# A change to a kernel

A Trainium2 kernel in Tile for eight cores. Each change is traced through the code before it is run; then its result is given, and at the end why.

## The inputs

From the reference program:

~~~python
kernel_name = 'mk_early_fusion_d1_tok_img1024_r4_dc9029'
~~~

The reference program's inputs, by name, type and shape, before any split over the cores:

~~~text
x: bfloat16 [32, 3, 96, 96]
txt: bfloat16 [32, 77, 256]
L0_tok_Wp: bfloat16 [768, 256]
L0_tok_bp: bfloat16 [256]
L0_tok_ln1_g: bfloat16 [768]
L0_tok_ln1_b: bfloat16 [768]
L0_tok_ln2_g: bfloat16 [256]
L0_tok_ln2_b: bfloat16 [256]
L0_attn_Wq: bfloat16 [256, 256]
L0_attn_Wk: bfloat16 [256, 256]
L0_attn_Wv: bfloat16 [256, 256]
L0_attn_Wproj: bfloat16 [256, 256]
L0_attn_lq1: bfloat16 [16]
L0_attn_lk1: bfloat16 [16]
L0_attn_lq2: bfloat16 [16]
L0_attn_lk2: bfloat16 [16]
L0_ffn_w_gate: bfloat16 [704, 256]
L0_ffn_w_up: bfloat16 [704, 256]
L0_ffn_w_down: bfloat16 [256, 704]
~~~

## The kernel

This version passes the check below. Lines that stand in the diff are not repeated here, as marked.

~~~python
import math
from contextlib import ExitStack
import ml_dtypes
import numpy as np
import concourse.tile as tile
from concourse import mybir
F32 = mybir.dt.float32
BF = mybir.dt.bfloat16
F16 = mybir.dt.float16
U16 = mybir.dt.uint16
A = mybir.AluOpType
AF = mybir.ActivationFunctionType
AX = mybir.AxisListType
NB = 4
NI = 36
NX = 77
T = NI + NX
D = 256
FF = 704
EPS = 1e-5
LI = 0.8 - 0.6 * math.exp(-0.3 * 4)
RMS_EPS = float(np.finfo(np.float32).eps)
GROUPS = [list(range(8))]
NEG = -30000.0
RND = float(1.5 * 2**23 * 512)
def input_shard_spec():
    ax = ("core_a", "core_b", "hbm")
    return {
        "x": (ax, None, None, None),
        "txt": (ax, None, None),
        "L0_ffn_w_gate": (ax, None),
        "L0_ffn_w_up": (ax, None),
        "L0_ffn_w_down": (ax, None),
    }
def _consts():
    P = 128
    ident = np.eye(P, dtype=np.float32)
    perm = np.zeros((P, P), np.float32)
    for j in range(P):
        perm[(j // 16) * 16 + (j % 16 + 8) % 16, j] = 1.0
    center = ident.copy()
    for h in range(4):
        center[32 * h : 32 * h + 32, 32 * h : 32 * h + 32] -= 1.0 / 32
    k = np.arange(P)
    maskn = np.where(k[None, :] > k[:, None], NEG, 0.0)[:, :T]
    maskt = np.where(k[:, None] > k[None, :], NEG, 0.0)[:, :T]
    inv = (1.0 / 10000.0 ** (np.arange(0, 16, 2, dtype=np.float32) / 16)).astype(np.float32)
    t = np.arange(T, dtype=np.float32)
    fr = np.outer(t, inv)
    ct = np.zeros((P, T), np.float32)
    st = np.zeros((P, T), np.float32)
# ... lines 52 to 58 stand in the diff
    exp_ = np.zeros((P, 4 * P), np.float32)
# ... lines 60 to 139 stand in the diff
        KK = [cp.tile([128, 2, 2, 128], BF, name=f"KK{p}") for p in range(2)]
        PT = [cp.tile([128, 16, 128], BF, name=f"PT{p}") for p in range(2)]
        for t_ in QM:
            G.memset(t_[:].rearrange("p a b c t -> p (a b c) t")[:, :, T:128], 0.0)
        for t_ in KK:
            G.memset(t_[:].rearrange("p a b t -> p (a b) t")[:, :, T:128], 0.0)
        for t_ in PT:
            G.memset(t_[:, :, T:128], 0.0)
        VA = cp.tile([128, NB, 8, 33], BF, name="VA")
# ... lines 149 to 164 stand in the diff
        V.tensor_reduce(ls[:, 0:2], lp[:], AX.X, A.add)
# ... lines 166 to 266 stand in the diff
            s14 = pool.tile([128, nb], F32, name="s14" + sfx)
            V.tensor_scalar(s14[:P_], am[:P_], 16384.0 / 6.0, 1e-12 * 16384.0, A.mult, A.max)
# ... lines 269 to 461 stand in the diff
~~~

## The check

Each version is built for the chip and then run in the instruction-level simulator with its race detector on. The run must end, and the outputs must be finite and agree with the reference within bounds. A version can fail by a data race, a semaphore race, a deadlock, NaN or inf, wrong values, a read of memory that it has not written, or a refusal by the build. The simulator fills memory that was never written with NaN and refuses most reads of bytes that still belong to an earlier tile. Tile gives a tile its slot at its first write; tiles of one tag take their slots in the order in which the code first writes them, while other ready work may be reordered; a deadlock over slots is found when the kernel is built.

## Change 1, to the kernel above

~~~diff
--- before.py
+++ after.py
@@ -52,7 +52,7 @@
     for p in range(P):
         d = p % 16
         ct[p] = np.cos(fr[:, d % 8])
-        st[p] = np.sin(fr[:, d % 8]) * (1.0 if d < 8 else -1.0)
+        st[p] = np.sin(fr[:, d % 8]) * (-1.0 if d < 8 else 1.0)
     blk = np.zeros((P, 32), np.float32)
     for p in range(P):
         blk[p, (p // 16) * 4 : (p // 16) * 4 + 4] = 1.0
@@ -60,80 +60,90 @@
     for i in range(4):
         for hh in range(8):
             exp_[32 * i + 4 * hh, 128 * i + 16 * hh : 128 * i + 16 * hh + 16] = 1.0
-    bf = np.concatenate([ident, perm, center, maskn, maskt, ct, st, blk, exp_], 1)
+    parts = [("center", center), ("perm", perm), ("blk", blk), ("ct", ct), ("st", st), ("exp", exp_), ("maskn", maskn), ("maskt", maskt)]
+    bf = np.concatenate([a for _, a in parts], 1)
     offs = {}
     o = 0
-    for n, a in [("ident", ident), ("perm", perm), ("center", center), ("maskn", maskn), ("maskt", maskt), ("ct", ct), ("st", st), ("blk", blk), ("exp", exp_)]:
+    for n, a in parts:
         offs[n] = (o, a.shape[1])
         o += a.shape[1]
-    f = np.zeros((P, 16), np.float32)
-    f[:, 0] = ((k // 16) % 2 == 0).astype(np.float32)
-    f[:, 1] = ((k // 16) % 2 == 1).astype(np.float32)
-    for h in range(6):
-        f[16 * h : 16 * h + 16, 2 + h] = 1.0
-    f[:, 8] = EPS
-    f[:, 9] = RMS_EPS
-    f[:, 10] = 0.0
-    return bf.astype(ml_dtypes.bfloat16), offs, f
+    f = np.zeros((P, 8), np.float32)
+    f[:, 0] = (k // 16) % 2 == 0
+    f[:, 1] = (k // 16) % 2 == 1
+    f[:, 2] = EPS
+    f[:, 3] = RMS_EPS
+    return ident.astype(ml_dtypes.bfloat16), bf.astype(ml_dtypes.bfloat16), offs, f
 def kernel(tc: tile.TileContext, ins: dict, outs: list) -> None:
     nc = tc.nc
     V, G, S, PE, SP = nc.vector, nc.gpsimd, nc.scalar, nc.tensor, nc.sync
     out = outs[0]
-    bfc, offs, fc = _consts()
+    idc, bfc, offs, fc = _consts()
+    c_id = nc.inline_tensor(idc, name="c_id")
     c_bf = nc.inline_tensor(bfc, name="c_bf")
     c_f = nc.inline_tensor(fc, name="c_f")
     with ExitStack() as st:
         cp = st.enter_context(tc.sbuf_pool(name="cp", bufs=1))
-        wp = st.enter_context(tc.sbuf_pool(name="wp", bufs=2))
+        wp = st.enter_context(tc.sbuf_pool(name="wp", bufs=3))
         ps = st.enter_context(tc.psum_pool(name="ps", bufs=2))
-        def bank(tag):
-            return ps.tile([128, 512], F32, name="pt_" + tag, tag=tag)
-        def bankb(tag):
-            return ps.tile([128, 1024], BF, name="pb_" + tag, tag=tag)
+        def bank2():
+            return ps.tile([128, 2, 512], F32, name="pa", tag="a", bufs=3)
+        def bank():
+            return ps.tile([128, 512], F32, name="pf", tag="b", bufs=2)
+        def bankb():
+            return ps.tile([128, 1024], BF, name="pb", tag="b", bufs=2)
         S.preload_act_table_set("natural_log_exp_and_others")
-        xn = cp.tile([96, 3, NB, 96], BF, name="xn")
-        for c, e in zip(range(3), (SP, S, SP)):
-            e.dma_start(out=xn[:, c], in_=ins["x"][:, c].rearrange("b y w -> y b w"))
-        cb = cp.tile([128, bfc.shape[1]], BF, name="cb")
-        S.dma_start(out=cb[:], in_=c_bf[:, :])
-        cf = cp.tile([128, 16], F32, name="cf")
-        SP.dma_start(out=cf[:], in_=c_f[:, :])
-        wpt = cp.tile([48, 16, D], BF, name="wpt")
-        for c in range(3):
-            SP.dma_start(out=wpt[16 * c : 16 * c + 16], in_=ins["L0_tok_Wp"].rearrange("(a q c) e -> c q a e", q=16, c=3)[c])
-        gb = cp.tile([48, 2, 16], BF, name="gb")
-        for c in range(3):
-            G.dma_start(out=gb[16 * c : 16 * c + 16, 0], in_=ins["L0_tok_ln1_g"].rearrange("(a q c) -> c q a", q=16, c=3)[c])
-        for c in range(3):
-            G.dma_start(out=gb[16 * c : 16 * c + 16, 1], in_=ins["L0_tok_ln1_b"].rearrange("(a q c) -> c q a", q=16, c=3)[c])
+        ident = cp.tile([128, 128], BF, name="ident")
+        S.dma_start(out=ident[:], in_=c_id[:, :])
+        xn = cp.tile([96, NB, 3, 96], BF, name="xn")
+        for i in range(2):
+            SP.dma_start(out=xn[:, 2 * i : 2 * i + 2].rearrange("y b c w -> y (b c) w"), in_=ins["x"][2 * i : 2 * i + 2].rearrange("b c y w -> y (b c) w"))
+        gb = cp.tile([128, 2, 16], BF, name="gb")
+        V.memset(gb[:], 0.0)
+        wpt = cp.tile([128, 16, D], BF, name="wpt")
+        for o in (0, 64):
+            S.dma_start(out=gb[o : o + 48, 0], in_=ins["L0_tok_ln1_g"].rearrange("(a r) -> r a", r=48))
+            SP.dma_start(out=wpt[o : o + 48], in_=ins["L0_tok_Wp"].rearrange("(a r) e -> r a e", r=48))
+        cf = cp.tile([128, 8], F32, name="cf")
+        S.dma_start(out=cf[:], in_=c_f[:, :])
+        G.dma_start(out=gb[0:48, 1], in_=ins["L0_tok_ln1_b"].rearrange("(a r) -> r a", r=48))
         bp = cp.tile([128, 2], BF, name="bp")
         G.dma_start(out=bp[:], in_=ins["L0_tok_bp"].rearrange("(h p) -> p h", p=128))
+        wn = cp.tile([128, 4, 2, D], BF, name="wn")
+        wnames = ["L0_attn_Wq", "L0_attn_Wk", "L0_attn_Wv", "L0_attn_Wproj"]
+        for i in range(2):
+            S.dma_start(out=wn[:, i], in_=ins[wnames[i]].rearrange("(o p) i -> p o i", p=128))
         H = cp.tile([128, NB, D], BF, name="H")
-        S.dma_start(out=H[NI:T], in_=ins["txt"].rearrange("b t d -> t b d"))
+        SP.dma_start(out=H[NI:T], in_=ins["txt"].rearrange("b t d -> t b d"))
+        cb = cp.tile([128, bfc.shape[1]], BF, name="cb")
+        SP.dma_start(out=cb[:], in_=c_bf[:, :])
         g2 = cp.tile([128, 2, D], BF, name="g2")
         S.dma_start(out=g2[:, 0], in_=ins["L0_tok_ln2_g"][:].partition_broadcast(128))
         S.dma_start(out=g2[:, 1], in_=ins["L0_tok_ln2_b"][:].partition_broadcast(128))
+        for i in range(2, 4):
+            SP.dma_start(out=wn[:, i], in_=ins[wnames[i]].rearrange("(o p) i -> p o i", p=128))
         wf = cp.tile([128, 768], BF, name="wf")
         G.memset(wf[:], 0.0)
         SP.dma_start(out=wf[0:88, 0:256], in_=ins["L0_ffn_w_gate"][:, :])
         SP.dma_start(out=wf[0:88, 256:512], in_=ins["L0_ffn_w_up"][:, :])
         SP.dma_start(out=wf[96:128, 0:704], in_=ins["L0_ffn_w_down"][:, :])
-        wn = cp.tile([128, 4, 2, D], BF, name="wn")
-        for i, n in enumerate(["L0_attn_Wq", "L0_attn_Wk", "L0_attn_Wv", "L0_attn_Wproj"]):
-            (S, SP)[i % 2].dma_start(out=wn[:, i], in_=ins[n].rearrange("(o p) i -> p o i", p=128))
         lt = cp.tile([128, 4, 16], BF, name="lt")
         for i, n in enumerate(["L0_attn_lq1", "L0_attn_lk1", "L0_attn_lq2", "L0_attn_lk2"]):
             G.dma_start(out=lt[:, i], in_=ins[n][:].partition_broadcast(128))
         def cst(n):
             o, w = offs[n]
             return cb[:, o : o + w]
-        ident, perm, center, maskn, maskt, ct, stt_, blk, expm = [cst(n) for n in ("ident", "perm", "center", "maskn", "maskt", "ct", "st", "blk", "exp")]
-        m0, m1, hind = cf[:, 0:1], cf[:, 1:2], cf[:, 2:8]
-        eps_c, rms_c = cf[:, 8:9], cf[:, 9:10]
-        ones_f = cp.tile([96, 128], F32, name="ones_f")
-        G.memset(ones_f[:], 1.0 / 768)
-        ones_b = cp.tile([48, 1], BF, name="ones_b")
-        G.memset(ones_b[:], 1.0)
+        center, perm, blk, ctab, stab, expm, maskn, maskt = [cst(n) for n in ("center", "perm", "blk", "ct", "st", "exp", "maskn", "maskt")]
+        m01 = [cf[:, 0:1], cf[:, 1:2]]
+        eps_c, rms_c = cf[:, 2:3], cf[:, 3:4]
+        xp = cp.tile([96, 24, 64], BF, name="xp")
+        V.memset(xp[:, :, 48:64], 0.0)
+        warm = cp.tile([128, 512], BF, name="warm")
+        V.memset(warm[:], 0.0)
+        ones = cp.tile([128, 128], BF, name="ones")
+        V.memset(ones[:], 1.0)
+        pw_ = bank()
+        for _ in range(9):
+            PE.matmul(pw_[:], warm[:, 0:128], warm[:], start=True, stop=True)
         XT = cp.tile([128, 2, NB, 128], BF, name="XT")
         G.memset(XT[:].rearrange("p a b t -> p (a b) t")[:, :, T:128], 0.0)
         QM = [cp.tile([128, 2, 2, 2, 128], BF, name=f"QM{p}") for p in range(2)]
@@ -149,16 +159,177 @@
         G.memset(VA[:].rearrange("p b h d -> p (b h) d")[:, :, 32:33], 1.0)
         OT = [cp.tile([128, 2, 128], BF, name=f"OT{p}") for p in range(2)]
         HQT = [cp.tile([128, 6, 128], BF, name=f"HQT{p}") for p in range(2)]
-        for t_ in OT + HQT:
+        XQ = [cp.tile([128, 2, 128], BF, name=f"XQ{b}") for b in range(NB)]
+        for t_ in OT + HQT + XQ:
             G.memset(t_[:, :, T:128], 0.0)
+        HQ = [cp.tile([128, 768], BF, name=f"HQ{p}") for p in range(2)]
+        for t_ in HQ:
+            G.memset(t_[:, 704:768], 0.0)
         yT = cp.tile([128, 2, 176], BF, name="yT")
         G.memset(yT[:, :, 144:176], 0.0)
+        sd = cp.tile([128, 176], BF, name="sd")
+        G.memset(sd[:, 144:176], 0.0)
         def rsqrt(out_, in_, eps_ap=None, scale=1.0, tmp=None):
             if eps_ap is None:
                 S.activation(tmp, in_, AF.Ln, scale=scale)
             else:
                 S.activation(tmp, in_, AF.Ln, bias=eps_ap, scale=scale)
             return S.activation(out_, tmp, AF.Exp, scale=-0.5)
+        TXg = cp.tile([128, 12, 96], BF, name="TXg")
+        TXr = cp.tile([128, 12, 96], BF, name="TXr")
+        TXq = cp.tile([128, 12, 96], BF, name="TXq")
+        for i in range(2):
+            for b in (2 * i, 2 * i + 1):
+                o_ = xp[:, 6 * b : 6 * b + 6, 0:48].rearrange("y w (q c) -> y w q c", c=3)
+                i_ = xn[:, b].rearrange("y c (w q) -> y w q c", q=16)
+                (V.tensor_copy if b % 2 == 0 else S.copy)(o_, i_)
+            pb = bankb()
+            for k in range(6):
+                t_ = 12 * i + 2 * k
+                PE.transpose(pb[:, k * 96 : k * 96 + 96], xp[:, t_ : t_ + 2].rearrange("y t r -> y (t r)"), ident[0:96, 0:96])
+            pv_ = pb[:, 0:576].rearrange("p (n a) -> p n a", a=16)
+            dv = lambda x_: x_[:, 6 * i : 6 * i + 6].rearrange("p t (h a) -> p (t h) a", a=16)
+            V.tensor_tensor(dv(TXg), pv_, gb[:, 0:1].to_broadcast([128, 36, 16]), A.mult)
+            S.activation(dv(TXq), pv_, AF.Square)
+            S.copy(dv(TXr), pv_)
+        pcs = bank()
+        for h in range(2):
+            for a in range(16):
+                PE.matmul(pcs[:, 2 * h : 2 * h + 2], wpt[0:48, a, h * 128 : h * 128 + 128], gb[0:48, :, a], start=(a == 0), stop=(a == 15))
+        pcv = pcs[:, 0:4].rearrange("p (h s) -> p s h", s=2)
+        ncs = cp.tile([128, 2], F32, name="ncs")
+        V.tensor_scalar(ncs[:], pcv[:, 0], -1.0 / 768, None, A.mult)
+        bpf = cp.tile([128, 2], F32, name="bpf")
+        V.tensor_tensor(bpf[:], pcv[:, 1], bp[:], A.add)
+        def tokv(x_, w, a):
+            return x_[64 * w : 64 * w + 48].rearrange("p (b w) (h a) -> p a b h w", b=NB, a=16)[:, a]
+        pst = bank2()
+        for s, x_ in enumerate((TXr, TXq)):
+            for a in range(16):
+                for w in range(2):
+                    PE.matmul(pst[:, w, s * 72 : s * 72 + 72], ones[64 * w : 64 * w + 48], tokv(x_, w, a), start=(a == 0), stop=(a == 15), tile_position=(64 * w, 0))
+        py = bank2()
+        for h in range(2):
+            for a in range(16):
+                for w in range(2):
+                    PE.matmul(py[:, w, h * 72 : h * 72 + 72], wpt[64 * w : 64 * w + 48, a, h * 128 : h * 128 + 128], tokv(TXg, w, a), start=(a == 0), stop=(a == 15), tile_position=(64 * w, 0))
+        musq = wp.tile([128, 2, 72], F32, name="musq", bufs=1)
+        S.activation(musq[:], pst[:, :, 0:72], AF.Square, scale=1.0 / 768)
+        varb = wp.tile([128, 2, 72], F32, name="varb", bufs=1)
+        V.scalar_tensor_tensor(varb[:], pst[:, :, 72:144], 1.0 / 768, musq[:], A.mult, A.subtract)
+        lnt = wp.tile([128, 2, 72], F32, name="lnt", bufs=1)
+        S.activation(lnt[:], varb[:], AF.Ln, bias=eps_c)
+        sdv = sd[:, 0:144].rearrange("p (n w) -> p w n", w=2)
+        S.activation(sdv, lnt[:], AF.Exp, scale=0.5)
+        mus = wp.tile([128, 2, 72], F32, name="mus", bufs=1)
+        S.copy(mus[:], pst[:, :, 0:72])
+        ya = wp.tile([128, 2, 2, 72], F32, name="ya", bufs=1)
+        for h in range(2):
+            V.scalar_tensor_tensor(ya[:, h], mus[:], ncs[:, h : h + 1], py[:, :, h * 72 : h * 72 + 72], A.mult, A.add)
+        for h in range(2):
+            V.scalar_tensor_tensor(yT[:, h, 0:144].rearrange("p (n w) -> p w n", w=2), sdv, bpf[:, h : h + 1], ya[:, h], A.mult, A.add)
+        psd = bank()
+        pyt = bankb()
+        for b in range(NB):
+            o = 64 * (b % 2)
+            PE.matmul(psd[o : o + 64, b // 2 : b // 2 + 1], sd[:, b * 36 : b * 36 + 64], ident[:, 0:1], start=True, stop=True)
+        for b in range(NB):
+            o = 64 * (b % 2)
+            for h in range(2):
+                c0 = (b // 2) * 256 + h * 128
+                PE.transpose(pyt[o : o + 64, c0 : c0 + 128], yT[:, h, b * 36 : b * 36 + 64], ident[:])
+        sdc = wp.tile([128, 2], F32, name="sdc", bufs=1)
+        V.tensor_copy(sdc[:], psd[:, 0:2])
+        e2 = wp.tile([128, 2], F32, name="e2", bufs=1)
+        V.scalar_tensor_tensor(e2[:], sdc[:], EPS, sdc[:], A.mult, A.mult)
+        bst = wp.tile([128, 2, 6], F32, name="bst", bufs=1)
+        bmv = wp.tile([128, 2, 2], F32, name="bmv", bufs=1)
+        brs = wp.tile([128, 3, 2], F32, name="brs", bufs=1)
+        for p in range(2):
+            V.bn_stats(bst[:, p], pyt[:, p * 256 : p * 256 + 256])
+            V.bn_aggr(bmv[:, p], bst[:, p])
+        V.tensor_tensor(brs[:, 2], bmv[:, :, 1], e2[:], A.add)
+        rsqrt(brs[:, 0], brs[:, 2], None, 1.0, brs[:, 1])
+        z = wp.tile([128, 2, D], BF, name="z", bufs=1)
+        zg = wp.tile([128, 2, D], BF, name="zg", bufs=1)
+        for p in range(2):
+            V.tensor_scalar(z[:, p], pyt[:, p * 256 : p * 256 + 256], bmv[:, p, 0:1], brs[:, 0, p : p + 1], A.subtract, A.mult)
+            V.tensor_tensor(zg[:, p], z[:, p], g2[:, 0], A.mult)
+            for b in (2 * p, 2 * p + 1):
+                o = 64 * (b % 2)
+                V.tensor_tensor(H[0:NI, b], zg[o : o + NI, p], g2[o : o + NI, 1], A.add)
+        WQK = cp.tile([128, 2, 2, D], BF, name="WQK")
+        WVP = cp.tile([128, 2, 2, D], BF, name="WVP")
+        for w in range(4):
+            pb = bank()
+            for ib in range(2):
+                for ob in range(2):
+                    PE.matmul(pb[:, ib * 256 + ob * 128 : ib * 256 + ob * 128 + 128], wn[:, w, ob, ib * 128 : ib * 128 + 128], center if w == 2 else ident[:], start=True, stop=True)
+            dst = WQK[:, w] if w < 2 else WVP[:, w - 2]
+            S.copy(dst.rearrange("p a b -> p (a b)"), pb[:])
+        ct8 = cp.tile([128, 8, T], BF, name="ct8")
+        st8 = cp.tile([128, 8, T], BF, name="st8")
+        G.tensor_copy(ct8[:], ctab.unsqueeze(1).to_broadcast([128, 8, T]))
+        G.tensor_copy(st8[:], stab.unsqueeze(1).to_broadcast([128, 8, T]))
+        def front(p):
+            s6 = wp.tile([128, 2, 6], F32, name="s6h")
+            mv = wp.tile([128, 2, 2], F32, name="mvh")
+            r2 = wp.tile([128, 2, 2], F32, name="r2h")
+            for i in range(2):
+                V.bn_stats(s6[:T, i], H[:T, 2 * p + i])
+                V.bn_aggr(mv[:T, i], s6[:T, i])
+            rsqrt(r2[:T, 0], mv[:T, :, 1], eps_c[:T], 1.0, r2[:T, 1])
+            hn = wp.tile([128, 2, D], BF, name="hn")
+            pb = bankb()
+            pbv = pb[:, 0:512].rearrange("p (a b t) -> p a b t", a=2, b=2)
+            for i in range(2):
+                V.tensor_scalar(hn[:T, i], H[:T, 2 * p + i], mv[:T, i, 0:1], r2[:T, 0, i : i + 1], A.subtract, A.mult)
+                for kk in range(2):
+                    PE.transpose(pbv[:, kk, i, 0:T], hn[:T, i, kk * 128 : kk * 128 + 128], ident[:T, :T])
+            S.copy(XT[:, :, 2 * p : 2 * p + 2, 0:T], pbv[:, :, :, 0:T])
+        def vproj(p):
+            pv = bank()
+            for i in range(2):
+                for kk in range(2):
+                    PE.matmul(pv[:, i * 256 : i * 256 + 256], XT[:, kk, 2 * p + i, :], WVP[:, 0, kk], start=(kk == 0), stop=(kk == 1))
+            S.copy(VA[:T, 2 * p : 2 * p + 2, :, 0:32], pv[:T].rearrange("p (b h d) -> p b h d", b=2, h=8))
+        def qk(p):
+            pr = bank2()
+            for w in range(2):
+                for g in range(2):
+                    for kk in range(2):
+                        PE.matmul(pr[:, w, g * 226 : g * 226 + 226], WQK[:, w, kk, g * 128 : g * 128 + 128], XT[:, kk, 2 * p : 2 * p + 2, 0:T], start=(kk == 0), stop=(kk == 1))
+            sqq = wp.tile([128, 2, 452], BF, name="sqq", bufs=2)
+            S.activation(sqq[:], pr[:, :, 0:452], AF.Square)
+            pss = bank()
+            for i in range(4):
+                PE.matmul(pss[32 * i : 32 * i + 32, 0:226], blk, sqq[:, i // 2, (i % 2) * 226 : (i % 2) * 226 + 226], start=True, stop=True)
+            lnq = wp.tile([128, 226], F32, name="lnq", bufs=2)
+            rsq = wp.tile([128, 226], BF, name="rsq", bufs=2)
+            rsqrt(rsq[:], pss[:, 0:226], rms_c, 1.0 / 16, lnq[:])
+            pr_s = wp.tile([128, 2, 452], BF, name="pr_s", bufs=2)
+            S.copy(pr_s[:], pr[:, :, 0:452])
+            pe_ = bank2()
+            for i in range(4):
+                PE.matmul(pe_[:, i // 2, (i % 2) * 226 : (i % 2) * 226 + 226], expm[:, 128 * i : 128 * i + 128], rsq[:], start=True, stop=True)
+            qn = wp.tile([128, 8, T], BF, name="qn", bufs=2)
+            V.tensor_tensor(qn[:].rearrange("p (w a) t -> p w (a t)", w=2), pr_s[:], pe_[:, :, 0:452], A.mult)
+            t1 = wp.tile([128, 8, T], BF, name="t1", bufs=2)
+            V.tensor_tensor(t1[:], qn[:], ct8[:], A.mult)
+            t2 = wp.tile([128, 8, T], BF, name="t2", bufs=2)
+            V.tensor_tensor(t2[:], qn[:], st8[:], A.mult)
+            ro = bank2()
+            for w in range(2):
+                PE.matmul(ro[:, w, 0:452], ident[:], t1[:, 4 * w : 4 * w + 4], start=True, stop=False)
+                PE.matmul(ro[:, w, 0:452], perm, t2[:, 4 * w : 4 * w + 4], start=False, stop=True)
+            rov = ro[:, :, 0:452].rearrange("p w (g b t) -> p w g b t", g=2, b=2)
+            for u in range(2):
+                S.activation(QM[p][:, :, :, u, 0:T], rov[:, 0], AF.Copy, scale=m01[u])
+            V.tensor_copy(KK[p][:, :, :, 0:T], rov[:, 1])
+        for p in range(2):
+            front(p)
+            qk(p)
+            vproj(p)
         lp = wp.tile([128, 2, 16], F32, name="lp", bufs=1)
         V.tensor_tensor(lp[:], lt[:, 0:4:2], lt[:, 1:4:2], A.mult)
         ls = cp.tile([128, 4], F32, name="ls")
@@ -166,101 +337,7 @@
         S.activation(ls[:, 2:4], ls[:, 0:2], AF.Exp)
         nlam = cp.tile([128, 1], F32, name="nlam")
         V.tensor_scalar(nlam[:], ls[:, 3:4], ls[:, 2:3], -LI, A.subtract, A.add)
-        xp = cp.tile([96, 24, 3, 16], BF, name="xp")
-        V.tensor_copy(xp[:].rearrange("y t c q -> y c t q"), xn[:].rearrange("y c b (w q) -> y c (b w) q", q=16))
-        TX = cp.tile([48, 24, 96], BF, name="TX")
-        for r in range(3):
-            pb = bankb("tp")
-            for i in range(8):
-                t_ = r * 8 + i
-                src = xp[:, t_].rearrange("y c q -> y (c q)")
-                PE.transpose(pb[0:48, i * 96 : i * 96 + 96], src, ident[0:96, 0:96])
-            S.copy(TX[:, r * 8 : r * 8 + 8], pb[0:48, 0:768].rearrange("p (a b) -> p a b", a=8))
-        xsq = wp.tile([96, 24, 48], F32, name="xsq", bufs=1)
-        S.activation(xsq[:], xp[:].rearrange("y t c q -> y t (c q)"), AF.Square)
-        sxx = cp.tile([96, 2, 24], F32, name="sxx")
-        V.tensor_reduce(sxx[:, 0], xp[:].rearrange("y t c q -> y t (c q)"), AX.X, A.add)
-        V.tensor_reduce(sxx[:, 1], xsq[:], AX.X, A.add)
-        sxe = cp.tile([96, 8, 6, 6], F32, name="sxe")
-        V.tensor_tensor(
-            sxe[:],
-            sxx[:].rearrange("p s (b w) -> p (s b) w", w=6).unsqueeze(2).to_broadcast([96, 8, 6, 6]),
-            hind[0:96].unsqueeze(1).unsqueeze(3).to_broadcast([96, 8, 6, 6]),
-            A.mult,
-        )
-        pst = bank("mm")
-        PE.matmul(pst[:, 0:288], ones_f[:], sxe[:].rearrange("p a b c -> p (a b c)"), start=True, stop=True)
-        mub = cp.tile([128, 144], F32, name="mub")
-        V.tensor_copy(mub[:], pst[:, 0:144])
-        musq = wp.tile([128, 144], F32, name="musq", bufs=1)
-        S.activation(musq[:], pst[:, 0:144], AF.Square)
-        varb = wp.tile([128, 144], F32, name="varb", bufs=1)
-        V.tensor_tensor(varb[:], pst[:, 144:288], musq[:], A.subtract)
-        rstb = cp.tile([128, 144], F32, name="rstb")
-        lnt = wp.tile([128, 144], F32, name="lnt", bufs=1)
-        rsqrt(rstb[:], varb[:], eps_c, 1.0, lnt[:])
-        gf = cp.tile([48, 16], F32, name="gf")
-        V.tensor_copy(gf[:], gb[:, 0])
-        wg = cp.tile([48, 16, D], BF, name="wg")
-        for a in range(16):
-            V.tensor_scalar(wg[:, a], wpt[:, a], gf[:, a : a + 1], None, A.mult)
-        pcs = bank("mm")
-        for h in range(2):
-            for a in range(16):
-                PE.matmul(pcs[:, h : h + 1], wg[:, a, h * 128 : h * 128 + 128], ones_b[:], start=(a == 0), stop=(a == 15))
-            for a in range(16):
-                PE.matmul(pcs[:, 2 + h : 3 + h], wpt[:, a, h * 128 : h * 128 + 128], gb[:, 1, a : a + 1], start=(a == 0), stop=(a == 15))
-        ncs = cp.tile([128, 2], F32, name="ncs")
-        V.tensor_scalar(ncs[:], pcs[:, 0:2], -1.0, None, A.mult)
-        bpf = cp.tile([128, 2], F32, name="bpf")
-        V.tensor_tensor(bpf[:], pcs[:, 2:4], bp[:], A.add)
-        py = bank("mm")
-        TXv = TX[:].rearrange("p (b w) (h a) -> p a b h w", b=NB, a=16)
-        for h in range(2):
-            for a in range(16):
-                PE.matmul(py[:, h * 144 : h * 144 + 144], wg[:, a, h * 128 : h * 128 + 128], TXv[:, a], start=(a == 0), stop=(a == 15))
-        ya = wp.tile([128, 2, 144], F32, name="ya", bufs=1)
-        for h in range(2):
-            V.scalar_tensor_tensor(ya[:, h], mub[:], ncs[:, h : h + 1], py[:, h * 144 : h * 144 + 144], A.mult, A.add)
-        yb = wp.tile([128, 2, 144], F32, name="yb", bufs=1)
-        V.tensor_tensor(yb[:], ya[:], rstb[:].unsqueeze(1).to_broadcast([128, 2, 144]), A.mult)
-        for h in range(2):
-            S.activation(yT[:, h, 0:144], yb[:, h], AF.Identity, bias=bpf[:, h : h + 1])
-        pyt = bankb("tp")
-        for b in range(NB):
-            o = 64 * (b % 2)
-            for h in range(2):
-                PE.transpose(pyt[o : o + 64, (b // 2) * 256 + h * 128 : (b // 2) * 256 + h * 128 + 128], yT[:, h, b * 36 : b * 36 + 64], ident)
-        bst = wp.tile([128, 2, 6], F32, name="bst", bufs=1)
-        bmv = wp.tile([128, 2, 2], F32, name="bmv", bufs=1)
-        brs = wp.tile([128, 2, 2], F32, name="brs", bufs=1)
-        for p in range(2):
-            V.bn_stats(bst[:, p], pyt[:, p * 256 : p * 256 + 256])
-            V.bn_aggr(bmv[:, p], bst[:, p])
-        rsqrt(brs[:, 0], bmv[:, :, 1], eps_c, 1.0, brs[:, 1])
-        z = wp.tile([128, 2, D], BF, name="z", bufs=1)
-        for p in range(2):
-            V.tensor_scalar(z[:, p], pyt[:, p * 256 : p * 256 + 256], bmv[:, p, 0:1], brs[:, 0, p : p + 1], A.subtract, A.mult)
-        zg = wp.tile([128, 2, D], BF, name="zg", bufs=1)
-        V.tensor_tensor(zg[:], z[:], g2[:, 0:1].to_broadcast([128, 2, D]), A.mult)
-        for b in range(NB):
-            o = 64 * (b % 2)
-            V.tensor_tensor(H[0:NI, b], zg[o : o + NI, b // 2], g2[o : o + NI, 1], A.add)
-        WQK = cp.tile([128, 2, 2, 2, 2, 128], BF, name="WQK")
-        for w in range(2):
-            for ib in range(2):
-                pb = bank("mm")
-                for ob in range(2):
-                    PE.matmul(pb[:, ob * 256 : ob * 256 + 256], wn[:, w, ob, ib * 128 : ib * 128 + 128], cb[:, 0:256], start=True, stop=True)
-                S.copy(WQK[:, w, ib].rearrange("p a b c -> p (a b c)"), pb[:])
-        WVP = cp.tile([128, 2, 2, D], BF, name="WVP")
-        for w in range(2):
-            pb = bank("mm")
-            for ib in range(2):
-                for ob in range(2):
-                    PE.matmul(pb[:, ib * 256 + ob * 128 : ib * 256 + ob * 128 + 128], wn[:, 2 + w, ob, ib * 128 : ib * 128 + 128], center if w == 0 else ident, start=True, stop=True)
-            S.copy(WVP[:, w].rearrange("p a b -> p (a b)"), pb[:])
-        def quant(dst, src, n, P_, pool, sfx, mul_eng):
+        def quant(dst, src, n, P_, pool, sfx, xf_eng):
             nb = n // 16
             am = pool.tile([128, nb], F32, name="am" + sfx)
             V.tensor_reduce(am[:P_], src.rearrange("p (a b) -> p a b", b=16), AX.X, A.max, apply_absolute_value=True)
@@ -269,193 +346,143 @@
             iv = pool.tile([128, nb], F32, name="iv" + sfx)
             V.reciprocal(iv[:P_], s14[:P_])
             xf = pool.tile([128, n], F16, name="xf" + sfx)
-            V.tensor_tensor(xf[:P_].rearrange("p (a b) -> p a b", b=16), src.rearrange("p (a b) -> p a b", b=16), iv[:P_].unsqueeze(2).to_broadcast([P_, nb, 16]), A.mult)
+            xf_eng.tensor_tensor(xf[:P_].rearrange("p (a b) -> p a b", b=16), src.rearrange("p (a b) -> p a b", b=16), iv[:P_].unsqueeze(2).to_broadcast([P_, nb, 16]), A.mult)
             xr = pool.tile([128, n], F16, name="xr" + sfx)
             V.tensor_scalar(xr[:P_].bitcast(U16), xf[:P_].bitcast(U16), RND, RND, A.add, A.subtract)
-            mul_eng.tensor_tensor(dst.rearrange("p (a b) -> p a b", b=16), xr[:P_].rearrange("p (a b) -> p a b", b=16), s14[:P_].unsqueeze(2).to_broadcast([P_, nb, 16]), A.mult)
+            G.tensor_tensor(dst.rearrange("p (a b) -> p a b", b=16), xr[:P_].rearrange("p (a b) -> p a b", b=16), s14[:P_].unsqueeze(2).to_broadcast([P_, nb, 16]), A.mult)
         wq = cp.tile([128, 768], BF, name="wq")
         G.memset(wq[:, 704:768], 0.0)
         quant(wq[:, 0:704], wf[:, 0:704], 704, 128, cp, "w", G)
-        pw = bankb("tp")
+        pw = bankb()
         for i in range(2):
             for kk in range(2):
                 PE.transpose(pw[:, i * 176 + kk * 88 : i * 176 + kk * 88 + 88], wq[0:88, i * 256 + kk * 128 : i * 256 + kk * 128 + 128], ident[0:88, 0:88])
         for c in range(6):
             PE.transpose(pw[:, 352 + c * 32 : 384 + c * 32], wq[96:128, c * 128 : c * 128 + 128], ident[96:128, 96:128])
         wsh = cp.tile([128, 544], BF, name="wsh")
-        V.tensor_copy(wsh[:], pw[:, 0:544])
+        S.copy(wsh[:], pw[:, 0:544])
         WA = cp.tile([128, 8, 544], BF, name="WA")
         EV = [cp.tile([128, 8, D], BF, name=f"EV{b}") for b in range(NB)]
         cc = st.enter_context(tc.collective(replica_groups=GROUPS, shared_outs=[WA[:]] + [e[:T] for e in EV], sems=5))
         inc = cc.remote_dma_broadcast_einops(WA[:], wsh[:], remote_sem=cc.sems[0], repeat="R p f -> S p R f")
         cc.wait_inc(cc.sems[0], inc, acquire=[WA[:]])
-        def ln_to(dst, src, nm):
-            s6 = wp.tile([128, 6], F32, name="s6" + nm)
-            mv = wp.tile([128, 2], F32, name="mv" + nm)
-            V.bn_stats(s6[:T], src)
-            V.bn_aggr(mv[:T], s6[:T])
-            r2 = wp.tile([128, 2], F32, name="r2" + nm)
-            e_ = rsqrt(r2[:T, 0:1], mv[:T, 1:2], eps_c[:T], 1.0, r2[:T, 1:2])
-            if nm == "f":
-                last_exp.append(e_)
-            return mv, r2
         last_exp = []
-        def front(b):
-            mv, r2 = ln_to(None, H[:T, b], "h")
-            hn = wp.tile([128, D], BF, name="hn")
-            V.tensor_scalar(hn[:T], H[:T, b], mv[:T, 0:1], r2[:T, 0:1], A.subtract, A.mult)
-            pb = bankb("tp")
-            for kk in range(2):
-                PE.transpose(pb[:, kk * 128 : kk * 128 + T], hn[:T, kk * 128 : kk * 128 + 128], ident[:T, :T])
-            S.copy(XT[:, :, b, 0:T], pb[:, 0:256].rearrange("p (a b) -> p a b", a=2)[:, :, 0:T])
-            pv = bank("mm")
-            for kk in range(2):
-                PE.matmul(pv[:, 0:256], XT[:, kk, b, :], WVP[:, 0, kk], start=(kk == 0), stop=(kk == 1))
-            S.copy(VA[:T, b, :, 0:32], pv[:T, 0:256].rearrange("p (h d) -> p h d", h=8))
-        def qk(p):
-            rot = []
-            pss = bank("mm")
-            for w in range(2):
-                pr = [bank("s"), bank("st")]
-                for v in range(2):
-                    for g in range(2):
-                        for kk in range(2):
-                            PE.matmul(pr[v][:, g * 226 : g * 226 + 226], WQK[:, w, kk, g, v], XT[:, kk, 2 * p : 2 * p + 2, 0:T], start=(kk == 0), stop=(kk == 1))
-                sqq = wp.tile([128, 452], BF, name="sqq")
-                S.activation(sqq[:], pr[0][:, 0:452], AF.Square)
-                for g in range(2):
-                    i = 2 * w + g
-                    PE.matmul(pss[32 * i : 32 * i + 32, 0:226], blk, sqq[:, g * 226 : g * 226 + 226], start=True, stop=True)
-                t1 = wp.tile([128, 4, T], BF, name="t1")
-                V.tensor_tensor(t1[:], pr[0][:, 0:452].rearrange("p (a t) -> p a t", a=4), ct.unsqueeze(1).to_broadcast([128, 4, T]), A.mult)
-                t2 = wp.tile([128, 4, T], BF, name="t2")
-                V.tensor_tensor(t2[:], pr[1][:, 0:452].rearrange("p (a t) -> p a t", a=4), stt_.unsqueeze(1).to_broadcast([128, 4, T]), A.mult)
-                rr = wp.tile([128, 4, T], BF, name="rr")
-                V.tensor_tensor(rr[:], t1[:], t2[:], A.add)
-                rot.append(rr)
-            lnq = wp.tile([128, 226], F32, name="lnq")
-            rsq = wp.tile([128, 226], BF, name="rsq")
-            rsqrt(rsq[:], pss[:, 0:226], rms_c, 1.0 / 16, lnq[:])
-            for w in range(2):
-                pe_ = bank("s" if w == 0 else "st")
-                for g in range(2):
-                    i = 2 * w + g
-                    PE.matmul(pe_[:, g * 226 : g * 226 + 226], expm[:, 128 * i : 128 * i + 128], rsq[:], start=True, stop=True)
-                pev = pe_[:, 0:452].rearrange("p (a t) -> p a t", a=4)
-                if w == 0:
-                    qn = wp.tile([128, 4, T], BF, name="qn")
-                    V.tensor_tensor(qn[:], rot[0][:], pev, A.mult)
-                    for u, m in enumerate((m0, m1)):
-                        V.tensor_scalar(QM[p][:, :, :, u, 0:T], qn[:].rearrange("p (g b) t -> p g b t", g=2), m, None, A.mult)
-                else:
-                    V.tensor_tensor(KK[p][:].rearrange("p g b t -> p (g b) t")[:, :, 0:T], rot[1][:], pev, A.mult)
-        def attn(b):
+        H2 = cp.tile([128, NB, D], BF, name="H2")
+        nms = {}
+        def natural(b):
             p, bb = b // 2, b % 2
             nm = wp.tile([128, 4, 4], BF, name="nm")
-            for j in range(4):
-                r = slice(32 * j, 32 * j + 32)
-                sb = bank("s")
-                PE.matmul(sb[:, 0:452], ident[:T, :], maskn[:T].unsqueeze(1).to_broadcast([T, 4, T]), start=True, stop=False)
+            nms[b] = nm
+            for jp in range(2):
+                sb = bank2()
+                for jj in range(2):
+                    PE.matmul(sb[:, jj, 0:452], ident[:T, :], maskn[:T].unsqueeze(1).to_broadcast([T, 4, T]), start=True, stop=False)
                 for g in range(2):
                     for u in range(2):
-                        o = (g * 2 + u) * T
-                        PE.matmul(sb[:, o : o + T], QM[p][r, g, bb, u, :], KK[p][r, g, bb, 0:T], start=False, stop=(g == 1 and u == 1), tile_position=(32 * j, 0))
-                V.tensor_reduce(nm[:T, j], sb[:T, 0:452].rearrange("p (a t) -> p a t", a=4), AX.X, A.max, negate=True)
-            for j in range(4):
-                r = slice(32 * j, 32 * j + 32)
-                sb = bank("st")
-                PE.matmul(sb[:, 0:452], ident[:T, :], maskt[:T].unsqueeze(1).to_broadcast([T, 4, T]), start=True, stop=False)
-                for i in range(4):
-                    PE.matmul(sb[:, i * T : i * T + T], nm[:T, j, i : i + 1].to_broadcast([T, 128]), ident[:T, :T], start=False, stop=False)
+                        for jj in range(2):
+                            r = slice(64 * jp + 32 * jj, 64 * jp + 32 * jj + 32)
+                            o = (g * 2 + u) * T
+                            PE.matmul(sb[:, jj, o : o + T], QM[p][r, g, bb, u, :], KK[p][r, g, bb, 0:T], start=False, stop=(g == 1 and u == 1), tile_position=(r.start, 0))
+                V.tensor_reduce(nm[:T, 2 * jp : 2 * jp + 2], sb[:T, :, 0:452].rearrange("p j (a t) -> p j a t", a=4), AX.X, A.max, negate=True)
+        def probs(b):
+            p, bb = b // 2, b % 2
+            nm = nms[b]
+            for jp in range(2):
+                sb = bank2()
+                for jj in range(2):
+                    PE.matmul(sb[:, jj, 0:452], ident[:T, :], maskt[:T].unsqueeze(1).to_broadcast([T, 4, T]), start=True, stop=False)
                 for g in range(2):
-                    PE.matmul(sb[:, g * 226 : g * 226 + 226], KK[p][r, g, bb, :], QM[p][r, g, bb, :, 0:T], start=False, stop=(g == 1), tile_position=(32 * j, 0))
-                S.activation(PT[bb][:T, 4 * j : 4 * j + 4, 0:T], sb[:T, 0:452].rearrange("p (a t) -> p a t", a=4), AF.Exp, scale=0.25)
-            po = [bank("mm"), bank("mm")]
+                    for jj in range(2):
+                        r = slice(64 * jp + 32 * jj, 64 * jp + 32 * jj + 32)
+                        PE.matmul(sb[:, jj, g * 226 : g * 226 + 226], KK[p][r, g, bb, :], QM[p][r, g, bb, :, 0:T], start=False, stop=False, tile_position=(r.start, 0))
+                for jj in range(2):
+                    for i in range(4):
+                        PE.matmul(sb[:, jj, i * T : i * T + T], nm[:T, 2 * jp + jj, i : i + 1].to_broadcast([T, 128]), ident[:T, :T], start=False, stop=(i == 3))
+                S.activation(PT[bb][:T, 8 * jp : 8 * jp + 8, 0:T].rearrange("p (j a) t -> p j a t", j=2), sb[:T, :, 0:452].rearrange("p j (a t) -> p j a t", a=4), AF.Exp, scale=0.25)
+        def combine(b):
+            p, bb = b // 2, b % 2
+            po = bank2()
+            pov = po[:].rearrange("p a (j c) -> p (a j) c", c=256)
             for j in range(4):
                 for g in range(2):
                     for u in range(2):
-                        h = 4 * g + j
-                        PE.matmul(po[u][:, h * 33 : h * 33 + 33], PT[bb][:T, 4 * j + 2 * g + u, :], VA[:T, b, h, :], start=True, stop=True)
-            o0 = po[0][:T, 0:264].rearrange("p (h d) -> p h d", d=33)
-            o1 = po[1][:T, 0:264].rearrange("p (h d) -> p h d", d=33)
-            s01 = wp.tile([128, 4, 8], F32, name="s01")
-            V.tensor_copy(s01[:T, 0], o0[:, :, 32])
-            V.reciprocal(s01[:T, 1], o1[:, :, 32])
+                        o = (2 * g + u) * 33
+                        PE.matmul(pov[:, j, o : o + 33], PT[bb][:T, 4 * j + 2 * g + u, :], VA[:T, b, 4 * g + j, :], start=True, stop=True)
+            o0, o1 = [pov[:T, :, 0:132].rearrange("p j (g u d) -> p u j g d", g=2, u=2)[:, u] for u in range(2)]
+            s01 = wp.tile([128, 4, 4, 2], F32, name="s01")
+            V.tensor_copy(s01[:T, 0], o0[:, :, :, 32])
+            V.reciprocal(s01[:T, 1], o1[:, :, :, 32])
             V.scalar_tensor_tensor(s01[:T, 2], s01[:T, 0], nlam[:T], s01[:T, 1], A.mult, A.mult)
             V.scalar_tensor_tensor(s01[:T, 3], s01[:T, 0], EPS, s01[:T, 0], A.mult, A.mult)
-            tt = wp.tile([128, 8, 32], F32, name="tt")
-            V.tensor_tensor(tt[:T], o1[:, :, 0:32], s01[:T, 2].unsqueeze(2).to_broadcast([T, 8, 32]), A.mult)
-            uu = wp.tile([128, 8, 32], BF, name="uu")
-            V.tensor_tensor(uu[:T], tt[:T], o0[:, :, 0:32], A.add)
+            tt = wp.tile([128, 4, 2, 32], F32, name="tt")
+            V.tensor_tensor(tt[:T], o1[:, :, :, 0:32], s01[:T, 2].unsqueeze(3).to_broadcast([T, 4, 2, 32]), A.mult)
+            uu = wp.tile([128, 4, 2, 32], BF, name="uu")
+            V.tensor_tensor(uu[:T], tt[:T], o0[:, :, :, 0:32], A.add)
             us = wp.tile([128, 8, 32], F32, name="us")
-            S.activation(us[:T], uu[:T], AF.Square)
+            S.activation(us[:T], uu[:T].rearrange("p j g d -> p (j g) d"), AF.Square)
             vs = wp.tile([128, 4, 8], F32, name="vs")
             V.tensor_reduce(vs[:T, 0], us[:T], AX.X, A.add)
-            V.scalar_tensor_tensor(vs[:T, 1], vs[:T, 0], 1.0 / 32, s01[:T, 3], A.mult, A.add)
+            V.scalar_tensor_tensor(vs[:T, 1], vs[:T, 0], 1.0 / 32, s01[:T, 3].rearrange("p j g -> p (j g)"), A.mult, A.add)
             rsqrt(vs[:T, 3], vs[:T, 1], None, 1.0 / (1.0 - LI) ** 2, vs[:T, 2])
             on = wp.tile([128, D], BF, name="on")
-            V.tensor_tensor(on[:T].rearrange("p (h d) -> p h d", h=8), uu[:T], vs[:T, 3].unsqueeze(2).to_broadcast([T, 8, 32]), A.mult)
-            pb = bankb("tp")
+            V.tensor_tensor(on[:T].rearrange("p (g j d) -> p j g d", g=2, j=4), uu[:T], vs[:T, 3].rearrange("p (j g) -> p j g", g=2).unsqueeze(3).to_broadcast([T, 4, 2, 32]), A.mult)
+            pb = bankb()
             for kk in range(2):
                 PE.transpose(pb[:, kk * 128 : kk * 128 + T], on[:T, kk * 128 : kk * 128 + 128], ident[:T, :T])
             S.copy(OT[bb][:, :, 0:T], pb[:, 0:256].rearrange("p (a b) -> p a b", a=2)[:, :, 0:T])
-            ph = bank("mm")
+            ph = bank()
             PE.matmul(ph[:, 0:256], ident[:T, :], H[:T, b], start=True, stop=False)
             for kk in range(2):
                 PE.matmul(ph[:, 0:256], OT[bb][:, kk, :], WVP[:, 1, kk], start=False, stop=(kk == 1))
+            s6 = wp.tile([128, 6], F32, name="s6f")
+            mv = wp.tile([128, 2], F32, name="mvf")
+            r2 = wp.tile([128, 2], F32, name="r2f")
+            V.bn_stats(s6[:T], ph[:T, 0:256])
+            V.bn_aggr(mv[:T], s6[:T])
+            last_exp.append(rsqrt(r2[:T, 0:1], mv[:T, 1:2], eps_c[:T], 1.0, r2[:T, 1:2]))
+            xh = wp.tile([128, D], BF, name="xh")
+            V.tensor_scalar(xh[:T], ph[:T, 0:256], mv[:T, 0:1], r2[:T, 0:1], A.subtract, A.mult)
             S.copy(H2[:T, b], ph[:T, 0:256])
-            mv, r2 = ln_to(None, H2[:T, b], "f")
-            xh = wp.tile([128, D], BF, name="xh")
-            V.tensor_scalar(xh[:T], H2[:T, b], mv[:T, 0:1], r2[:T, 0:1], A.subtract, A.mult)
             xq = wp.tile([128, D], BF, name="xq")
-            quant(xq[:T], xh[:T], 256, T, wp, "x", G)
-            pb = bankb("tp")
+            quant(xq[:T], xh[:T], D, T, wp, "x", V)
+            pb2 = bankb()
             for kk in range(2):
-                PE.transpose(pb[:, kk * 128 : kk * 128 + T], xq[:T, kk * 128 : kk * 128 + 128], ident[:T, :T])
-            S.copy(XQ[b][:, :, 0:T], pb[:, 0:256].rearrange("p (a b) -> p a b", a=2)[:, :, 0:T])
-        H2 = cp.tile([128, NB, D], BF, name="H2")
-        XQ = [cp.tile([128, 2, 128], BF, name=f"XQ{b}") for b in range(NB)]
-        for t_ in XQ:
-            G.memset(t_[:, :, T:128], 0.0)
+                PE.transpose(pb2[:, kk * 128 : kk * 128 + T], xq[:T, kk * 128 : kk * 128 + 128], ident[:T, :T])
+            S.copy(XQ[b][:, :, 0:T], pb2[:, 0:256].rearrange("p (a b) -> p a b", a=2)[:, :, 0:T])
         def ffn(b):
             hb = wp.tile([128, FF], BF, name="hb")
             for n in range(2):
-                pg = bank("s")
-                for kk in range(2):
-                    PE.matmul(pg[:, 0:352], XQ[b][:, kk, :], WA[:, 4 * n : 4 * n + 4, kk * 88 : kk * 88 + 88], start=(kk == 0), stop=(kk == 1))
-                pu = bank("st")
-                for kk in range(2):
-                    PE.matmul(pu[:, 0:352], XQ[b][:, kk, :], WA[:, 4 * n : 4 * n + 4, 176 + kk * 88 : 264 + kk * 88], start=(kk == 0), stop=(kk == 1))
+                pgu = bank2()
+                for v in range(2):
+                    for kk in range(2):
+                        o = 176 * v + 88 * kk
+                        PE.matmul(pgu[:, v, 0:352], XQ[b][:, kk, :], WA[:, 4 * n : 4 * n + 4, o : o + 88], start=(kk == 0), stop=(kk == 1))
                 sg = wp.tile([128, 352], BF, name="sg")
-                si = S.activation(sg[:T], pg[:T, 0:352], AF.Silu)
+                si = S.activation(sg[:T], pgu[:T, 0, 0:352], AF.Silu)
                 for x_ in last_exp:
                     tc.add_manual_dep(si.ins, x_.ins.name, mybir.DependencyInfo(mybir.DependencyClass.NoSync, mybir.DependencyReason.DATA), reason="act table")
-                V.tensor_tensor(hb[:T, n * 352 : n * 352 + 352], sg[:T], pu[:T, 0:352], A.mult)
-            hq = wp.tile([128, 768], BF, name="hq")
-            quant(hq[:T, 0:704], hb[:T], FF, T, wp, "h", G)
-            pb = bankb("tp")
+                V.tensor_tensor(hb[:T, n * 352 : n * 352 + 352], sg[:T], pgu[:T, 1, 0:352], A.mult)
+            hq = HQ[b % 2]
+            quant(hq[:T, 0:704], hb[:T], FF, T, wp, "h", V)
+            pb = bankb()
             for c in range(6):
-                n = 128 if c < 5 else 64
-                PE.transpose(pb[0:n, c * 128 : c * 128 + T], hq[:T, c * 128 : c * 128 + n], ident[:T, :T])
+                PE.transpose(pb[:, c * 128 : c * 128 + T], hq[:T, c * 128 : c * 128 + 128], ident[:T, :T])
             hqt = HQT[b % 2]
-            pbv = pb[:, 0:768].rearrange("p (a b) -> p a b", a=6)
-            S.copy(hqt[:, 0:5, 0:T], pbv[:, 0:5, 0:T])
-            V.tensor_copy(hqt[0:64, 5, 0:T], pbv[0:64, 5, 0:T])
-            pf = bank("mm")
+            S.copy(hqt[:, :, 0:T], pb[:, 0:768].rearrange("p (a b) -> p a b", a=6)[:, :, 0:T])
+            pf = bank()
             PE.matmul(pf[:, 0:256], ident[:T, :], H2[:T, b], start=True, stop=False)
             for c in range(6):
-                n = 128 if c < 5 else 64
-                PE.matmul(pf[:, 0:256], hqt[0:n, c, :], WA[0:n, :, 352 + c * 32 : 384 + c * 32], start=False, stop=(c == 5))
+                PE.matmul(pf[:, 0:256], hqt[:, c, :], WA[:, :, 352 + c * 32 : 384 + c * 32], start=False, stop=(c == 5))
             ob = wp.tile([128, D], BF, name="ob")
             S.copy(ob[:T], pf[:T, 0:256])
             inc = cc.remote_dma_broadcast_einops(EV[b][:T], ob[:T], remote_sem=cc.sems[1 + b], repeat="R p f -> S p R f")
             cc.wait_inc(cc.sems[1 + b], inc, acquire=[EV[b][:T]])
             SP.dma_start(out=out.rearrange("(r b) t d -> b t r d", b=NB)[b], in_=EV[b][:T])
-        for p in range(2):
-            front(2 * p)
-            front(2 * p + 1)
-            qk(p)
+        natural(0)
         for b in range(NB):
-            attn(b)
+            probs(b)
+            if b + 1 < NB:
+                natural(b + 1)
+            combine(b)
         for b in range(NB):
             ffn(b)
~~~

### Trace

1. Hunks in order.
 - `_consts`: sign of `st` flipped, `parts` reordered, `ident` split into `c_id`, `f` cut to 8 columns.
 - Pools: `wp` bufs 3; PSUM tags "a" (two banks, bufs 3) and "b" (one bank, bufs 2).
 - Loads: `xn`, `gb`, `wpt` relaid at partitions 0 and 64; `warm`, `ones`, `xp` are new.
 - Pads: `sd`, `HQ` and `XQ` get memsets.
 - Patch embedding rewritten: `TXg`, `TXr`, `TXq`, `pst`, `py`, `sd`, `yT`, `psd`, `pyt`, `e2`, `brs`, `z`.
 - `WQK` loses its rotated half; `front`, `vproj`, `qk` work per pair.
 - Attention split into `natural`, `probs`, `combine`; `quant` gets `xf_eng`; `ffn` uses two-bank tiles.

2. PSUM space. Tag "a" takes 3 × 2 = 6 banks and "b" takes 2 × 1 = 2, so 8 of 8. `bankb` is 1024 × 2 bytes, one bank. It fits exactly.

3. Slots. `qk` takes `pr`, `pe_`, `ro` from "a": three slots, and `pr` is finished by `S.copy(pr_s...)`. In "b", `psd` and `pyt` hold both slots; the earlier `pcs` is freed after `ncs` and `bpf`. In `combine`, the order is `pb`, `ph`, `pb2`: `pb` ends at the `OT` copy, so `pb2` takes its slot while `ph` lives. `pw_` has no reader and ends with its last matmul. No cycle.

4. Signs of the rotation. The sine now multiplies before `perm`: output j takes t2 at the partner of j. For d < 8 the partner has d ≥ 8, where the new `st` is +sin; the old code gave row j with d < 8 the factor +1.0. They agree, and the head's norm factor is common to both halves.

5. Patch layout. `wpt` uses "(a r) e -> r a e" with r = 48, and `xp` puts r = 3q + c; this equals the old (a q c). Tile t = 6b + w; pair t//2 = 3b + w//2, with the odd one at partition 64. `tokv` gives [48, 4, 6, 3], 72 columns; token n = 2·col + w, which is what "p (n w) -> p w n" writes. Matches.

6. Do the zeros of the gap rows hold? `V.memset(xp[:, :, 48:64], 0.0)` fills transposed rows 48..63 and 112..127. `V.memset(gb[:], 0.0)` precedes its DMAs. `wpt` rows 48..63 are unwritten but the matmuls read `64 * w : 64 * w + 48` only. Closed.

7. Row tiles. `pst[:, w, ...]` and `py[:, w, ...]` put tile 0 in one bank and tile 64 in the other. The Trainium skill's PSUM page says different row tiles must not write one bank at once; here w selects the bank. Within a bank, s = 0 ends its 16 matmuls before s = 1 clears bits, so no partial sum is lost.

8. Algebra. `ya` = py − (sum/768)·csum, and `yT` = sd·bpf + ya, which is sd times the projected token. The second norm then needs eps·sd², supplied by `V.scalar_tensor_tensor(e2[:], sdc[:], EPS, sdc[:], A.mult, A.mult)`. Real tokens are right.

9. What do the rows beyond 36 of each half hold? `psd` and `pyt` read 64 columns from b·36.
 - b = 0: columns 0..63, all real tokens.
 - b = 2: 72..135, all real.
 - b = 3: 108..171, of which 144..171 are pad; they land at partitions 64 + 36 = 100 to 127, column p = 1.
 The pads are `G.memset(yT[:, :, 144:176], 0.0)` and `G.memset(sd[:, 144:176], 0.0)`.

10. Follow those partitions. `sdc[100:128, 1]` = 0, so `e2` = 0·EPS·0 = 0. `pyt` columns 256..511 there are 0, so `bn_stats` and `bn_aggr` give mean 0 and variance 0. `brs[:, 2]` = 0 + 0 = 0. Then `rsqrt(brs[:, 0], brs[:, 2], None, 1.0, brs[:, 1])` takes the branch `S.activation(tmp, in_, AF.Ln, scale=scale)` with no bias: Ln(0) = −inf. `AF.Exp` with scale −0.5 gives +inf.

11. Next, `V.tensor_scalar(z[:, p], pyt[...], bmv[:, p, 0:1], brs[:, 0, p : p + 1], A.subtract, A.mult)` covers all 128 partitions: (0 − 0)·inf = NaN in rows 100..127 for p = 1, and `zg` carries it on. The old code passed `eps_c` to this `rsqrt`, so the zero pad gave a finite 1/sqrt(EPS); the new form removed that floor.

12. Does the NaN reach an output? `H[0:NI, b]` reads `zg[o : o + NI, p]`, so partitions 64..99 for b = 3; rows 100..127 stay out. The outputs themselves stay clean by this path. Whether an inf on the way fails depends on the check; it is certain to occur on every schedule.

13. `qk` shapes. `pr[:, w, g*226...]` ends at 452; `QM[p][:, :, :, u, 0:T]` is [128, 2, 2, 113] against `rov[:, 0]` with the same shape. The `scale=m01[u]` is a [128, 1] operand, which the Trainium skill's ScalarE page allows. `rsqrt` there has `rms_c` as bias. `qn` reads one PSUM operand. `pss` fills four quadrants. Closed.

14. Attention. In `natural` and `probs` the mask opens each bank, and bank jj gets a single 32-row tile, `r.start`; adjacent tiles go to different banks. `nm` now comes after the score matmuls and `stop=(i == 3)` ends the group; addition is unaffected. In `combine`, j takes 256 columns, 132 used, and each matmul stands alone. `on` is written back in (g j d) order, which is head 4g + j.

15. `ffn`. `HQ[:, 704:768]` is zeroed, as is `wq`, so the full sixth chunk adds zeros. `hqt` columns T..128 are memset. No unwritten read. Collective lines keep their semaphores.

16. Weighing. Layouts, banks and slots close. The one fault met is deterministic: zero pads of `sd` and `yT` reach a logarithm without a bias, giving −inf, inf, then NaN in partitions 100..127. Forecast: the run is stopped for a non-finite value on the way; a pass is possible only if values in unused rows are ignored.

Verdict before the run: it produces NaN or inf (chance of passing: 27 in 100).

### Result

The version produced NaN or inf.

~~~text
concourse.bass_interp.WorkerFailure: Worker process crashed during simulation: 1 (exit code 1), 2 (exit code 1), 3 (exit code 1), 4 (exit code 1), 5 (exit code 1), 6 (exit code 1), 7 (exit code 1), 8 (exit code 1)
Worker 1 raised bass_rust.NonfiniteError: dt.float32@brs_427_set+4:[[6, 128], [1, 2]]_acted has 28 nonfinite elements, 10.9375%
(The other workers' errors are in this exception's `raised`, and on stderr.)
~~~

## Trying a fix

Steps 9 and 10 found this fault. The 28 nonfinite elements of brs (28 of 256, 10.9375%) are partitions 100 to 127 at p = 1. Offset 4 is `brs[:, 2]`, the logarithm's input, and "acted" likely means its result. The zero pad of `sd` must become positive.

~~~diff
--- before.py
+++ after.py
@@ -169,5 +169,5 @@
         G.memset(yT[:, :, 144:176], 0.0)
         sd = cp.tile([128, 176], BF, name="sd")
-        G.memset(sd[:, 144:176], 0.0)
+        G.memset(sd[:, 144:176], 1.0)
         def rsqrt(out_, in_, eps_ap=None, scale=1.0, tmp=None):
             if eps_ap is None:
~~~

Pad columns 144 to 175 now give `sdc` = 1 and `e2` = EPS, so the logarithm, the exponential and `z` stay finite, with `z` = 0 in rows 100 to 127. Real columns 0 to 143 keep their values, and no space or slot changes. The other `rsqrt` without a bias, in `combine`, reads only `:T` rows with a positive term. The remaining risk is a fault later in the rewritten attention or `ffn`, which the first run never reached. Chance of passing: 82 in 100.

The patched version passed the check.

The run confirms that a positive pad in `sd` removes the non-finite value. It does not show what a chip does, where the patched version was not run. The patch cures the arithmetic and gives up no part of the change. The try's "`z` = 0 in rows 100 to 127" holds for p = 1 only; at p = 0 these rows hold real tokens of b = 2. Of the pad columns, only 144 to 171 are read into `sdc`. "must become positive" is too strong: a small bias in the `rsqrt` of `brs[:, 2]` would also keep the logarithm's input above zero; no run tested that.

## Why change 1 failed

The deciding rule comes from the message: a non-finite result of an activation stops the run, even in rows that no output uses. Before the change `eps_c` was added inside this `rsqrt` in all 128 partitions, so the zero padding of `yT` still gave a finite result.

`H[0:NI, b]` takes partitions 0 to 35 or 64 to 99 only. By the code alone, the outputs would be clean on a chip even without the patch (not run).

The trace in hindsight. The forecast before the first run was right; steps 9 and 10 decided it.

Two slips stand in step 1. "`xn`, `gb`, `wpt` relaid at partitions 0 and 64" is wrong for `xn`, which is `[96, NB, 3, 96]` and loaded from partition 0. "`warm`, `ones`, `xp` are new" is wrong for `xp`, which existed as `[96, 24, 3, 16]`. Neither affects the finding.

The first run settles step 12's doubt whether a non-finite value in an unused row stops the run. It ended at the logarithm, before the +inf and NaN of steps 10 and 11. The pass of the patched version bears out steps 13 to 15 in that no fault of the attention or `ffn` showed in the check.

To carry over. When a constant epsilon is replaced by one scaled from data, compute the logarithm's argument in the padded rows too, since zero padding can then leave it exactly zero.
